# A change to a kernel

A Trainium2 kernel in raw Bass. Each change is traced through the code before it is run; then its result is given, and at the end why.

## The inputs

From the reference program:

~~~python
kernel_name = 'mk_prb_d1_jaxref_r8_e9d5bd'
_drawn_inputs = setup_inputs
def setup_inputs(seed: int=0):
    np.random.seed(seed)
    _w = jnp.asarray
    def _L0_attn_setup():
        import jax, jax.numpy as jnp
        import numpy as np
        EMB, KDIM, B, S = (128, 64, 8, 256)
        key = jax.random.key(seed)
        kx, kq, kk, kv1, kv2 = jax.random.split(key, 5)
        def xavier(k, shape):
            fan_in, fan_out = shape
            lim = (6.0 / (fan_in + fan_out)) ** 0.5
            return jax.random.uniform(k, shape, jnp.float32, -lim, lim)
        return {'x': jax.random.normal(kx, (B, S, EMB), jnp.float32), 'w_q': xavier(kq, (EMB, KDIM)), 'w_k': xavier(kk, (EMB, KDIM)), 'w_v1': xavier(kv1, (EMB, KDIM)), 'w_v2': xavier(kv2, (KDIM, EMB))}
    _L0_attn_in = _L0_attn_setup()
    def _L0_ffn_setup():
        import jax, jax.numpy as jnp
        import numpy as np
        E = 16
        H = 128
        F = 256
        TOP_K = 1
        B, S = (2, 128)
        key = jax.random.key(seed)
        ks = jax.random.split(key, 7)
        s = 0.02
        return {'hidden_states': jax.random.normal(ks[0], (B, S, H), jnp.float32), 'w_router': jax.random.normal(ks[1], (E, H), jnp.float32) * s, 'gate_up_proj': jax.random.normal(ks[2], (E, H, 2 * F), jnp.float32) * s, 'down_proj': jax.random.normal(ks[3], (E, F, H), jnp.float32) * s, 'w_gate': jax.random.normal(ks[4], (F, H), jnp.float32) * s, 'w_up': jax.random.normal(ks[5], (F, H), jnp.float32) * s, 'w_down': jax.random.normal(ks[6], (H, F), jnp.float32) * s}
    _L0_ffn_in = _L0_ffn_setup()
    _d = {'L0_attn_x': _L0_attn_in['x'], 'L0_attn_w_q': _L0_attn_in['w_q'], 'L0_attn_w_k': _L0_attn_in['w_k'], 'L0_attn_w_v1': _L0_attn_in['w_v1'], 'L0_attn_w_v2': _L0_attn_in['w_v2'], 'L0_ffn_w_router': _L0_ffn_in['w_router'], 'L0_ffn_gate_up_proj': _L0_ffn_in['gate_up_proj'], 'L0_ffn_down_proj': _L0_ffn_in['down_proj'], 'L0_ffn_w_gate': _L0_ffn_in['w_gate'], 'L0_ffn_w_up': _L0_ffn_in['w_up'], 'L0_ffn_w_down': _L0_ffn_in['w_down']}
    _x0 = _d['L0_attn_x']
    _d['L0_attn_x'] = jax.random.normal(jax.random.fold_in(jax.random.key(seed), 1), (4, 1024, 128), dtype=_x0.dtype)
    del _x0
    return _d
def setup_inputs(seed=0):
    import zlib
    import numpy as np
    out = dict(_drawn_inputs(seed))
    spreads = {}
    factors = {'L0_ffn_w_router': 8.0,
     'L0_ffn_gate_up_proj': 8.0,
     'L0_ffn_down_proj': 8.0,
     'L0_ffn_w_gate': 6.961,
     'L0_ffn_w_up': 6.905,
     'L0_ffn_w_down': 6.879}
    for name, (base, spread) in spreads.items():
        noise = np.random.default_rng([zlib.crc32(name.encode()), seed]).standard_normal(out[name].shape)
        drawn = base * np.exp(spread * noise) if base else spread * noise
        out[name] = jnp.asarray(drawn.astype(out[name].dtype))
    for name, factor in factors.items():
        out[name] = (out[name] * factor).astype(out[name].dtype)
    return out
~~~

## The kernel

This version passes the check below. Parts that the changes do not touch are left out, as marked.

~~~python
from contextlib import ExitStack
import numpy as np
import concourse.bass as bass
import concourse.mybir as mybir
from concourse.alu_op_type import AluOpType as ALU
ACT = mybir.ActivationFunctionType
AX = mybir.AxisListType
F32 = mybir.dt.float32
F32R = mybir.dt.float32r
BF16 = mybir.dt.bfloat16
I32 = mybir.dt.int32
U32 = mybir.dt.uint32
U16 = mybir.dt.uint16
P = 128
GT = 4
GC = GT * P
# ... lines 17 to 19 left out
def build(nc, x, w_small, w_gate_up, w_down, scratch, y_rows, out):
    B, S, EMB = x.shape
    NT = B * S // P
    NG = NT // GT
    BT = S // P
    BG = BT // GT
    NE, FE = w_down.shape[1], w_down.shape[2]
    KD = 64
    FC = FE // P
# ... lines 29 to 44 stand in the diff
        top = [(nc.sbuf_base + 31) // 32 * 32]
        def size(shape, dt):
# ... lines 47 to 50 left out
        def sb(name, shape, dt=F32):
            t = nc.alloc_sbuf_tensor_at(name, shape, dt, offset=top[0])
            top[0] += size(shape, dt)
            return t
# ... lines 55 to 66 left out
        vr_all = sb("vr_all", [P, NT, VR])
        weh = sb("weh", [P, NE, 2 * FE], F32R)
        we_raw = nc.alloc_sbuf_tensor_at("we_raw", [P, NE, 2 * FE], F32, offset=top[0])
# ... lines 70 to 75 stand in the diff
        onesb = sb("onesb", [P, P], BF16)
        chosen = sb("chosen", [P, P], BF16)
        per_row = sb("per_row", [P, P], BF16)
        starts_b = sb("starts_b", [P, NE], BF16)
        lastf = sb("lastf", [P, NE])
# ... lines 81 to 84 left out
        total, mean, diff, sq, m2, both, var, rstd = [sb(f"ln{i}", [P, BT]) for i in range(8)]
        minus_half = sb("minus_half", [P, GT])
        table_use = sb("table_use", [P, 1])
        highest, score = sb("highest", [P, NT]), sb("score", [P, NT])
# ... lines 89 to 103 left out
        k_raw = sb("k_raw", [P, S])
        k_hi, k_lo = sb("k_hi", [P, S], F32R), sb("k_lo", [P, S], F32R)
# ... lines 106 to 113 stand in the diff
                           + [(f"sg{c}", [P, GC], F32) for c in range(FC)]
                           + [(f"h{c}", [P, GC], F32) for c in range(FC)]
                           + [("hot_eq", [P, BT, NE], F32), ("hot_sel", [P, BT, NE], F32),
                              ("hot_first", [P, BT], F32), ("xt", [P, GC], F32)])
        xth, xtl, sg, h = a[:XB], a[XB:2 * XB], a[2 * XB:2 * XB + FC], a[2 * XB + FC:2 * XB + 2 * FC]
        hot_eq, hot_sel, hot_first, xt = a[2 * XB + 2 * FC:]
        h_last = [nc.alloc_sbuf_tensor_at(f"h_last{c}", [P, GC], F32, offset=at)
# ... lines 121 to 128 stand in the diff
                           + [(f"esg{q}", [P, 2, FE], F32) for q in range(2)]
                           + [(f"eh{q}", [P, 2, FE], F32) for q in range(2)]
                           + [(f"eht{q}", [P, 2, FC, P], F32) for q in range(2)])
# ... lines 132 to 137 left out
        big = [psum(f"big{n}", 2 * GC) for n in range(2)]
        mid = [psum(f"mid{n}", GC) for n in range(2)]
        acc = [psum(f"acc{n}", GC) for n in range(2)]
        def sem(name, n=None):
            if n is None:
                return ctx.enter_context(nc.semaphore(name))
            return [ctx.enter_context(nc.semaphore(f"{name}{i}")) for i in range(n)]
        x_group_loaded = sem("x_group_loaded", 2)
        x_loaded, we_loaded, wed_loaded = sem("x_loaded", B), sem("we_loaded", B), sem("wed_loaded")
        ws_loaded = sem("ws_loaded")
# ... lines 148 to 154 stand in the diff
        xth_ready, xtl_ready = sem("xth_ready", 2), sem("xtl_ready", 2)
        vr_done, vr_kept = sem("vr_done", 2), sem("vr_kept", 2)
        qk_done, qk_kept = sem("qk_done", 2), sem("qk_kept", 2)
        gu_done, sg_ready, h_ready = sem("gu_done", 2), sem("sg_ready", 2), sem("h_ready", 2)
        ffn_done, shared_added = sem("ffn_done"), sem("shared_added", 2)
        top_ready, tanh_ready, score_ready = sem("top_ready"), sem("tanh_ready"), sem("score_ready")
        hot_step, onehot_ready = sem("hot_step"), sem("onehot_ready")
        weh_ready, wel_ready = sem("weh_ready"), sem("wel_ready")
        tiles_summed, ranked, ranks_used = sem("tiles_summed"), sem("ranked"), sem("ranks_used")
        starts_step, table_step, counted = sem("starts_step"), sem("table_step"), sem("counted")
        slots_ready, experts_ready = sem("slots_ready"), sem("experts_ready")
        row_sent = sem("row_sent", FLY)
        raw_ready, q_hi_ready, q_lo_ready = sem("raw_ready"), sem("q_hi_ready"), sem("q_lo_ready")
        k_hi_ready, k_lo_ready, k_hi_pieces = sem("k_hi_ready"), sem("k_lo_ready"), sem("k_hi_pieces")
        s_done, max_ready, exp_done = sem("s_done"), sem("max_ready"), sem("exp_done")
        pt_done, pt_ready, pv_done = sem("pt_done"), sem("pt_ready"), sem("pv_done")
        rden_ready, att_added, out_written = sem("rden_ready"), sem("att_added", 2), sem("out_written")
        last_added = sem("last_added")
        xe_loaded, ids_kept, scores_kept = sem("xe_loaded", 2), sem("ids_kept"), sem("scores_kept")
        xet_done, xeh_ready, xel_ready = sem("xet_done"), sem("xeh_ready"), sem("xel_ready")
        egu_done, esg_ready, eh_ready = sem("egu_done"), sem("esg_ready"), sem("eh_ready")
        eht_done, eht_ready = sem("eht_done"), sem("eht_ready")
        ey_done, y_ready, y_sent = sem("ey_done"), sem("y_ready"), sem("y_sent", NY)
        y_back, y_summed, last_summed = sem("y_back", 2 * B), sem("y_summed"), sem("last_summed")
# ... lines 179 to 183 left out
        block = ctx.enter_context(nc.Block())
        def score_block(i):
# ... lines 186 to 193 stand in the diff
        def spread(ap, n):
            return ap[:, :, None].to_broadcast([ap.shape[0], ap.shape[1], n])
# ... lines 196 to 226 left out
        def _(sp):
# ... lines 228 to 235 left out
            sp.dma_start(ws_raw[:, :], w_small).then_inc(ws_loaded, 16)
            def load_weights(b):
                e = slice(b * EB, (b + 1) * EB)
# ... lines 239 to 244 stand in the diff
                load_weights(b)
            def load_raw(col):
                for half in range(2):
                    at_half = slice(half * KD, (half + 1) * KD)
                    sp.dma_start(q_raw[at_half, :], qk_all[0:KD, bass.ds(col, S)]).then_inc(raw_ready, 16)
                    sp.dma_start(k_raw[at_half, :], qk_all[KD:P, bass.ds(col, S)]
                                 ).then_inc(raw_ready, 16)
            def store(t):
                sp.dma_start(out_tiles[:, bass.ds(t, GT), :], res[:, bass.ds(t, GT), :]).then_inc(out_written, 16)
# ... lines 254 to 260 left out
            sp.dma_start(wed[:, :, :], w_down).then_inc(wed_loaded, 16)
# ... lines 262 to 270 left out
            sp.wait_ge(experts_ready, 1)
# ... lines 272 to 312 left out
        def _(pool):
# ... lines 314 to 358 left out
            def weights_lo(t):
                pool.wait_ge(weh_ready, ON_DVE + ((t + 1) * LOW_PIECE - 1) // (2 * FE) + 1)
                cols = slice(t * LOW_PIECE, (t + 1) * LOW_PIECE)
                experts = slice(ON_DVE, NE)
# ... lines 363 to 399 left out
            def last_keys_lo(first, stop, n):
                pool.wait_ge(k_hi_pieces, n)
                last = pool.tensor_tensor(k_lo[:, first:stop], k_raw[:, first:stop],
# ... lines 403 to 439 left out
        def _(dve):
# ... lines 441 to 451 left out
            def statistics_2(b, u=None):
                t, n0 = ln_tiles(b, u)
                dve.wait_ge(ln_step, n0 + (BT if u is None else GT))
                dve.tensor_tensor(total[:, t], mean_e[:, t], mean_o[:, t], ALU.add).then_inc(ln_step, 1)
                dve.tensor_tensor(diff[:, t], mean_e[:, t], mean_o[:, t], ALU.subtract).then_inc(ln_step, 1)
                dve.tensor_tensor(m2[:, t], m2_e[:, t], m2_o[:, t], ALU.add).then_inc(ln_step, 1)
            def statistics_3(b, u=None):
                t, n0 = ln_tiles(b, u)
                dve.wait_ge(ln_step, n0 + (BT if u is None else GT) + 3)
# ... lines 461 to 464 left out
            def statistics_4(b, u=None):
                t, n0 = ln_tiles(b, u)
                dve.wait_ge(ln_step, n0 + (BT if u is None else GT) + 5)
                dve.scalar_tensor_tensor(out=both[:, t], in0=sq[:, t], scalar=P / 4, in1=m2[:, t], op0=ALU.mult,
                                         op1=ALU.add).then_inc(ln_step, 1)
            def statistics_5(b, u=None):
                t, n0 = ln_tiles(b, u)
                dve.wait_ge(ln_step, n0 + (BT if u is None else GT) + 6)
                dve.tensor_scalar(var[:, t], both[:, t], 1.0 / P, EPS, ALU.mult, ALU.add).then_inc(var_ready, 1)
            def normalize(g):
# ... lines 475 to 477 left out
                for t in range(GT):
                    dve.tensor_scalar(flat(rows[:, bass.ds(t0 + t, 1), 0:P]), flat(res[:, bass.ds(t0 + t, 1), :]),
                                      mean[:, u * GT + t:u * GT + t + 1], rstd[:, u * GT + t:u * GT + t + 1],
                                      ALU.subtract, ALU.mult).then_inc(xn_ready[u], 1)
# ... lines 482 to 486 left out
            def hidden(g, c):
# ... lines 488 to 490 left out
                dve.tensor_tensor((h if g < NG - 1 else h_last)[c][:, :], sg[c][:, :], big[c][:, GC:2 * GC], ALU.mult).then_inc(h_ready[c], 1)
            def add_shared(g):
                b, u = g // 2, g % 2
                dve.wait_ge(ffn_done, FIRST + g + 1)
                r = flat(res[:, bass.ds(g * GT, GT), :])
# ... lines 496 to 503 stand in the diff
                t = bass.ds((2 * b + u) * GT, GT)
                dve.wait_ge(tanh_ready, 2 * b + u + 1)
                dve.tensor_scalar(rows[:, t, SCORE], score[:, t], 0.5, 0.5, ALU.mult, ALU.add).then_inc(score_ready, 1)
            def choose(b, part):
                t = bass.ds(b * BT, BT)
# ... lines 509 to 515 stand in the diff
                    dve.tensor_tensor(sel, eq, repeat(lastf[:, :], BT), ALU.mult).then_inc(hot_step, 1)
                if part == 2:
                    dve.wait_ge(hot_step, 3 * b + 2)
                    dve.tensor_reduce(first, sel, AX.X, ALU.max).then_inc(hot_step, 1)
                if part == 3:
                    dve.wait_ge(hot_step, 3 * b + 3)
                    dve.tensor_tensor(onehot[:, :, t].rearrange("p e t -> p t e"), sel, spread(first, NE),
                                      ALU.is_equal).then_inc(onehot_ready, 1)
# ... lines 524 to 530 left out
            statistics(0, range(GT, BT))
            for part in (statistics_2, statistics_3, statistics_4, statistics_5):
# ... lines 533 to 539 stand in the diff
            dve.wait_ge(x_loaded[1], 16)
            statistics(1, range(BT))
# ... lines 542 to 593 left out
            def split_q_lo(b, half):
                cols = slice(half * S // 2, (half + 1) * S // 2)
# ... lines 596 to 599 left out
            def split_k(b, half):
                cols = slice(half * S // 2, (half + 1) * S // 2)
# ... lines 602 to 629 left out
            def name_experts():
# ... lines 631 to 642 left out
                dve.scalar_tensor_tensor(out=step_experts[:, :], in0=pair_code[:, 0:NP + 2],
                                         scalar=float(1 << 2 * CODE), in1=pair_code[:, 2:NP + 4], op0=ALU.mult,
                                         op1=ALU.add).then_inc(experts_ready, 1)
# ... lines 646 to 671 left out
            def row_max(b, i):
                dve.wait_ge(s_done, FIRST + b * BT + i + 1)
                buf, at = score_block(i)
                dve.tensor_reduce(negmax[:, i:i + 1], buf[:, at:at + (i + 1) * P], AX.X, ALU.max,
                                  negate=True).then_inc(max_ready, 1)
# ... lines 677 to 681 left out
            def add_returned(g):
                tiles = slice(g * GT, (g + 1) * GT)
                if g < BG * (B - 1):
                    dve.wait_ge(att_added[g % BG], FIRST + g // BG + 1)
# ... lines 686 to 703 stand in the diff
                        in1=r, op0=ALU.mult, op1=ALU.add)
                    if last_half:
                        last.then_inc(last_added, 1)
                if not last_half:
                    last.then_inc(att_added[g], 1)
            def first_half(b, first):
                if first:
                    for i in range(BT - 2):
                        row_max(b, i)
                        if i == 1:
                            add_shared(NG - 3)
                        if i == GT:
# ... lines 716 to 724 stand in the diff
                if not first:
# ... lines 726 to 731 left out
            def second_half(b, following):
                if b == B - 1:
                    for g in DVE_ORDER[:BG]:
                        add_returned(g)
                if b == B - 2 and following is not None:
                    for i in range(GT, BT - 1):
                        row_max(following, i)
                    return
                sums(b)
                if following is None:
                    add_attention(b, 0)
                    if b == B - 1:
                        for g in DVE_ORDER[BG:-1]:
                            add_returned(g)
                    return
                split_k(following, 0)
                split_q_lo(following, 0)
                add_attention(b, 0)
                row_max(following, 0)
                split_q_lo(following, 1)
                row_max(following, 1)
                split_k(following, 1)
                for i in range(2, BT - 2):
                    row_max(following, i)
                    if i < BT - 3:
                        weights_lo(3 * b + i + 2)
# ... lines 758 to 769 left out
            def expert_hidden(p, q, m):
                dve.wait_ge(esg_ready, p + 1)
                n = used(p)
                for v in range(n):
                    last = dve.scalar_tensor_tensor(out=eh[q][:, v, :], in0=esg[q][:, v, :],
# ... lines 775 to 777 left out
                last.then_inc(eh_ready, 1)
# ... lines 779 to 791 left out
            def rows_lo(p, q):
                dve.wait_ge(xeh_ready, p + 1)
                n = used(p)
                dve.tensor_tensor(flat(xel[q][:, 0:n, :]), rows_at(p)[:, 0:n * P],
                                  flat(xeh[q][:, 0:n, :]).bitcast(F32), ALU.subtract).then_inc(xel_ready, 1)
# ... lines 797 to 809 left out
        def _(act):
            def keep_xt(g):
# ... lines 812 to 816 left out
                act.copy(xt[:, :], acc[u][:, :]).then_inc(xt_kept[u], 1)
# ... lines 818 to 820 left out
                act.copy(xth[g % XB][:, :], xt[:, :]).then_inc(xth_ready[u], 1)
# ... lines 822 to 830 stand in the diff
                act.copy(qk_all[:, g * GC:(g + 1) * GC], mid[1][:, :]).then_inc(qk_kept[u], 1)
            def gate(g, c):
                act.wait_ge(gu_done[c], g + 1)
                act.wait_ge(h_ready[c], FIRST + g)
                act.activation(sg[c][:, :], big[c][:, 0:GC], ACT.Silu).then_inc(sg_ready[c], 1)
            def score_tanh(g):
                t = slice(g * GT, (g + 1) * GT)
                act.wait_ge(top_ready, g + 1)
                act.activation(score[:, t], highest[:, t], ACT.Tanh, scale=0.5).then_inc(tanh_ready, 1)
            def weights_hi(e):
                act.wait_ge(we_loaded[e // EB], 16)
                act.copy(flat(weh[:, e:e + 1, :]), flat(we_raw[:, e:e + 1, :])).then_inc(weh_ready, 1)
# ... lines 843 to 854 left out
            def split_q_hi(b, half):
                cols = slice(half * S // 2, (half + 1) * S // 2)
                act.wait_ge(raw_ready, 64 * b + 64)
                act.wait_ge(s_done, FIRST + b * BT)
                act.mul(q_hl[:, cols], q_raw[:, cols], float(KD) ** -0.5).then_inc(q_hi_ready, 1)
            def load_table(function):
                act.activation(table_use[:, :], minus_half[:, 0:1], function)
# ... lines 862 to 870 stand in the diff
            keep_qk(0)
# ... lines 872 to 899 left out
            def exp(b, i):
                act.wait_ge(max_ready, b * BT + i + 1)
                if not (isinstance(b, int) and b == 0):
                    act.wait_ge(pt_done, FIRST + (b - 1) * STEPS + (i if i < GT else GT + i) + 1)
                act.wait_ge(rden_ready, FIRST + b)
                buf, at = score_block(i)
                act.activation(prob[i][:, 0:(i + 1) * P], buf[:, at:at + (i + 1) * P], ACT.Exp,
                               bias=negmax[:, i:i + 1], accum_out=den[:, i:i + 1]).then_inc(exp_done, 1)
            def rows_hi(p, q):
                act.wait_ge(xet_done, p + 1)
                n = used(p)
                act.copy(flat(xeh[q][:, 0:n, :]), rows_at(p)[:, 0:n * P]).then_inc(xeh_ready, 1)
# ... lines 912 to 919 stand in the diff
                        exp(b, i)
                    for n in range(GT):
                        keep_pt(b, n)
                        if n < GT - 1:
                            exp(b, GT + n + 1)
                elif b == B - 1:
                    keep_pt(b, 0)
                    keep_pt(b, 1)
                    exp(b, BT - 1)
                    keep_pt(b, 2)
# ... lines 930 to 940 stand in the diff
                    for n in range(GT + 1, LATER + 1):
                        keep_pt(b, n)
                    rows_hi(0, 0)
                    rows_hi(1, 1)
                    return
                if b == B - 2:
                    for n in range(LATER + 2, STEPS):
# ... lines 948 to 961 stand in the diff
                if p == 5:
                    split_q_hi(B - 1, 1)
            phase_c(first_half, second_half)
            load_table(ACT.Silu)
            def expert_gate(p, q, m, loop):
# ... lines 967 to 970 left out
                for v in range(n):
                    last = act.activation(esg[q][:, v, :], big[q][:, v * GC:v * GC + FE], ACT.Silu,
                                          scale=slot_score[:, m, v:v + 1])
                last.then_inc(esg_ready, 1)
            def keep_rows(p, q, sent, r=None):
# ... lines 976 to 981 left out
                act.copy(flat(y[r][:, 0:n, :]), acc[0][:, 0:n * P]).then_inc(y_ready, 1)
# ... lines 983 to 1008 left out
        def _(pe):
# ... lines 1010 to 1014 left out
            def small(a0, a1):
                return wsh[:, a0 - QK0:a1 - QK0], wsl[:, a0 - QK0:a1 - QK0]
            def warm_up(n):
                for _ in range(n):
# ... lines 1019 to 1026 stand in the diff
                    pe.wait_ge(xn_ready[u], b * GT + t + 1)
                    last = pe.transpose(acc[u][:, t * P:(t + 1) * P], rows[:, g * GT + t, 0:P], identf[:, :])
                last.then_inc(xt_done[u], 1)
# ... lines 1030 to 1038 stand in the diff
                b, u = g // 2, g % 2
                pe.wait_ge(xtl_ready[u], b + 1)
                pe.wait_ge(qk_kept[1 - u], FIRST + b + u)
                product(mid[1][:, :], small(QK0, QK0 + P), (xth[g % XB][:, :], xtl[g % XB][:, :])
                        ).then_inc(qk_done[u], 1)
            def gate_up(g, c, between=None):
                pe.wait_ge(h_ready[c], FIRST + g)
                for n, w0 in enumerate((GATE0, UP0)):
                    last = product(big[c][:, n * GC:(n + 1) * GC], small(w0 + c * P, w0 + (c + 1) * P),
                                   (xth[g % XB][:, :], xtl[g % XB][:, :]))
                    if between and n == 0:
                        between()
# ... lines 1051 to 1059 stand in the diff
                for t in range(GT):
                    for c in range(FC):
                        cols = slice(t * P, (t + 1) * P)
                        last = pe.matmul(acc[u][:, cols], (h if g < NG - 1 else h_last)[c][:, cols],
                                         ws_raw[:, DOWN0 + c * P:DOWN0 + (c + 1) * P], start=c == 0,
                                         stop=c == FC - 1)
                    if between and t == GT // 2 - 1:
# ... lines 1067 to 1079 stand in the diff
            project_qk(0)
            gate_up(0, 0)
# ... lines 1082 to 1093 left out
            def count():
                pe.wait_ge(const_made, CONSTS)
                pe.wait_ge(tiles_summed, 2)
                pe.wait_ge(qk_kept[1], FIRST + B)
                pe.matmul(mid[1][:, 0:NE], onesb[:, :], upto_tile[:, :, NT - 1], start=True, stop=True
# ... lines 1099 to 1105 stand in the diff
                pe.matmul(mid[0][:, :], per_row[:, :], spread(starts_b[:, :], NT), start=False, stop=True
                          ).then_inc(ranked, 1)
# ... lines 1108 to 1122 left out
            def experts(p, q):
                if q == 0:
                    word[0] = pe.value_load(words[0:1, bass.ds(p // 2, 1)])
                e = [pe.snap((word[0] >> (4 * q + n) * CODE) & (NE - 1)) for n in range(4)]
                return e[:2], e[2:]
            ahead = []
            def transpose_rows(p, q):
# ... lines 1130 to 1132 left out
                for v in range(used(p)):
                    last = pe.transpose(rows_at(p)[:, v * P:(v + 1) * P], xe[q][:, v, 0:P], identf[:, :])
                last.then_inc(xet_done, 1)
            def scores(b, i):
                if i % GT == 0:
                    pe.wait_ge(q_lo_ready, 2 * b + i // GT + 1)
                    pe.wait_ge(k_lo_ready, FIRST + 2 * b + i // GT + 1)
                if b == 0 and i < GT:
                    pe.wait_ge(h_ready[i // 2], FIRST + NG)
                if b == B - 1 and i < GT:
                    pe.wait_ge(eh_ready, NP - 1 + i // 2)
                pe.wait_ge(exp_done, FIRST + b * BT + (-1, -1, 0, 0, 2, 4, 5, 6)[i] if b or i > 1 else FIRST)
                buf, at = score_block(i)
                q = q_hl[:, i * P:(i + 1) * P]
                for k0 in range(0, (i + 1) * P, GC):
                    k1 = min(k0 + GC, (i + 1) * P)
                    dst = buf[:, at + k0:at + k1]
                    pe.matmul(dst, q, k_hi[:, k0:k1], start=True, stop=False)
                    if k1 == (i + 1) * P:
                        pe.matmul(buf[:, at + i * P:at + k1], identb[:, :], causal[:, :], start=False, stop=False)
                    last = pe.matmul(dst, q, k_lo[:, k0:k1], start=False, stop=True)
                last.then_inc(s_done, 1)
            def transposes(b, n):
                kb, c0 = block_of(n)
                g = 0 if n < GT else 1
                pe.wait_ge(pt_ready, FIRST + b * STEPS + max(n - 1, 0))
                if b == B - 2 and n == LATER + 1:
                    pe.wait_ge(xel_ready, NP)
                if b == B - 2 and n == LATER + 2:
                    pe.wait_ge(eht_ready, NP)
                for r in range(c0 // P, GT):
                    pe.wait_ge(exp_done, FIRST + b * BT + g * GT + r + 1)
                    last = pe.transpose(mid[n % 2][:, r * P:(r + 1) * P],
                                        prob[g * GT + r][:, kb * P:(kb + 1) * P], identf[:, :])
                last.then_inc(pt_done, 1)
            def weigh(b, n):
                kb, c0 = block_of(n)
                g = 0 if n < GT else 1
                if kb == 0:
                    pe.wait_ge(att_added[g], FIRST + b)
                    if b == 0:
                        pe.wait_ge(shared_added[g], FIRST + B)
# ... lines 1175 to 1239 stand in the diff
                    pe.wait_ge(xel_ready, p + 1)
                    pe.wait_ge(eh_ready, p - 1 if loop else max(p - 1, 0))
                w = [flat(m[:, bass.ds(e[v], 1), :]) for m in (weh, wel)]
                product(big[q][:, v * GC:(v + 1) * GC], (xeh[q][:, v, :], xel[q][:, v, :]), w
                        ).then_inc(egu_done, 1)
            def transpose_hidden(p, q):
                pe.wait_ge(eh_ready, p + 1)
                pe.wait_ge(eht_ready, p)
                for v in range(used(p)):
                    for c in range(FC):
                        n = v * FC + c
                        last = pe.transpose(mid[1][:, n * P:(n + 1) * P], eh[q][:, v, c * P:(c + 1) * P],
                                            identf[:, :])
                last.then_inc(eht_done, 1)
            def down(p, q, e):
# ... lines 1255 to 1258 left out
                for v in range(used(p)):
                    for c in range(FC):
                        last = pe.matmul(acc[0][:, v * P:(v + 1) * P], eht[q][:, v, c, :],
                                         flat(wed[:, bass.ds(e[v], 1), c * P:(c + 1) * P]), start=c == 0,
                                         stop=c == FC - 1)
                last.then_inc(ey_done, 1)
            def step(p, q):
                e, e_before = ahead.pop()
                if live(p, False):
                    for v in range(used(p)):
                        gate_up(p, q, v, e, False)
# ... lines 1270 to 1275 stand in the diff
                if live(p - 1, False):
                    transpose_hidden(p - 1, 1 - q)
# ... lines 1278 to 1293 left out
            phase_e(first_half, second_half)
CONSTS = 14
LOW_PIECE = 64
# ... lines 1297 to 1302 stand in the diff
ROUND = float(1 << 30)
CODE = 4
# ... lines 1305 to 1310 left out
LATER = 7
FLY = 4
FIRST = 1
def block_of(n):
    kb = n if n < GT else n - GT
    return kb, (kb if n < GT else max(kb - GT, 0)) * P
def kernel(L0_attn_x, L0_attn_w_q, L0_attn_w_k, L0_attn_w_v1, L0_attn_w_v2, L0_ffn_w_router,
           L0_ffn_gate_up_proj, L0_ffn_down_proj, L0_ffn_w_gate, L0_ffn_w_up, L0_ffn_w_down):
    import concourse.bacc as bacc
    from concourse.bass_utils import run_bass_kernel_spmd
    x = np.ascontiguousarray(L0_attn_x)
# ... lines 1322 to 1331 stand in the diff
    slot_tiles = n_tokens // P + E
    nc = bacc.Bacc("TRN2", target_bir_lowering=False, num_devices=1)
    arrays = {"x": x, "w_small": w_small, "w_gate_up": np.ascontiguousarray(gate_up),
              "w_down": np.ascontiguousarray(down)}
# ... lines 1336 to 1341 left out
~~~

## The check

Each version is built for the chip and then run in the instruction-level simulator with its race detector on. The run must end, and the outputs must be finite and agree with the reference within bounds. A version can fail by a data race, a semaphore race, a deadlock, NaN or inf, wrong values, a read of memory that it has not written, or a refusal by the build. The simulator fills memory that was never written with NaN and refuses most reads of bytes that still belong to an earlier tile.

## Change 1, to the kernel above

~~~diff
--- before.py
+++ after.py
@@ -29,16 +29,16 @@
     NS = scratch.shape[0] // P
     NP = NS // 2
     ID, SCORE, ROW = P, P + 1, P + 2
-    VR = P + NE
+    VR = KD + NE
     EB = NE // B
     assert (S - K_FIRST) % K_PIECE == 0
     assert (NE - ON_DVE) * 2 * FE == NT * LOW_PIECE and NP % 6 == 0 and NE == 1 << CODE and EMB == P and BG == 2 and FC == 2 and w_gate_up.shape[2] == GC
-    V10, QK0 = 0, VR
+    QK0 = VR
     GATE0 = QK0 + 2 * KD
     UP0 = GATE0 + FE
-    DOWN0 = UP0 + FE
-    V20 = DOWN0 + FC * P
-    WS = V20 + P
+    V20 = UP0 + FE
+    DOWN0 = V20 + P
+    WS = DOWN0 + FC * P
     assert w_small.shape[1] == WS
     STEPS = GT + 2 * GT
     with ExitStack() as ctx:
@@ -70,6 +70,7 @@
         wel = sb("wel", [P, NE, 2 * FE], F32R)
         wed = sb("wed", [P, NE, FE])
         identf = sb("identf", [P, P])
+        wv2 = sb("wv2", [P, P])
         identb = sb("identb", [P, P], BF16)
         causal = sb("causal", [P, P], BF16)
         before = sb("before", [P, P], BF16)
@@ -106,8 +107,8 @@
         negmax, den, rden = sb("negmax", [P, BT]), sb("den", [P, BT]), sb("rden", [P, BT])
         att_start = top[0]
         ws_raw = sb("ws_raw", [P, WS])
-        wsh = sb("wsh", [P, DOWN0 - QK0], F32R)
-        wsl = sb("wsl", [P, DOWN0 - QK0], F32R)
+        wsh = sb("wsh", [P, V20 - QK0], F32R)
+        wsl = sb("wsl", [P, V20 - QK0], F32R)
         xth_at = top[0]
         a, a_end = overlay(top[0], [(f"xth{n}", [P, GC], F32R) for n in range(XB)]
                            + [(f"xtl{n}", [P, GC], F32R) for n in range(XB)]
@@ -121,8 +122,9 @@
                   for c, at in enumerate((xth_at + (NG - 3) % XB * size([P, GC], F32),
                                           xth_at + (XB + (NG - 3) % XB) * size([P, GC], F32)))]
         c, c_end = overlay(att_start, [(f"prob{i}", [P, (i + 1) * P], F32) for i in PROB_ORDER]
-                           + [(f"pt{n}", [P, GC], F32) for n in range(2)])
-        prob, pt = [c[PROB_ORDER.index(i)] for i in range(BT)], c[BT:]
+                           + [(f"pt{n}", [P, GC], F32) for n in range(PTS)]
+                           + [(f"mixed{g}", [P, GC], F32) for g in range(BG)])
+        prob, pt, mixed = [c[PROB_ORDER.index(i)] for i in range(BT)], c[BT:BT + PTS], c[BT + PTS:]
         (rt_over,), b_end = overlay(c_end, [("rt_over", [1, NS, NE], F32)])
         d, d_end = overlay(rows_start, [(f"xeh{q}", [P, 2, P], F32R) for q in range(2)]
                            + [(f"xel{q}", [P, 2, P], F32R) for q in range(2)]
@@ -148,7 +150,9 @@
         blanked, scratch_blank = sem("blanked"), sem("scratch_blank")
         const_made, const_step = sem("const_made"), sem("const_step")
         ws_split, ws_hi = sem("ws_split"), sem("ws_hi")
-        v12_done, v12_kept = sem("v12_done"), sem("v12_kept")
+        wv2_loaded = sem("wv2_loaded")
+        mixed_kept, mixed_out = sem("mixed_kept", 2), sem("mixed_out", 2)
+        last_kept, last_out = sem("last_kept"), sem("last_out")
         ln_step, var_ready, rstd_ready = sem("ln_step"), sem("var_ready"), sem("rstd_ready")
         xn_ready, xt_done = sem("xn_ready", 2), sem("xt_done", 2)
         xt_kept = sem("xt_kept", 2)
@@ -186,8 +190,8 @@
             at = (i % 2) * GC if i < GT else 0
             return big[i // 2 if i < GT else i % 2], at
         def weighed(b, g, r):
-            if isinstance(b, int) and b == B - 1 and g == 1 and r > 0:
-                return big[(r - 1) // 2][:, (r - 1) % 2 * GC:(r - 1) % 2 * GC + P]
+            if b == B - 1 and g == 1:
+                return big[r // 2][:, r % 2 * GC:r % 2 * GC + P]
             return acc[g][:, r * P:(r + 1) * P]
         def flat(ap):
             return ap.rearrange("p a b -> p (a b)")
@@ -239,6 +243,7 @@
                 sp.dma_start(we_raw[:, e, :], w_gate_up[:, e, :]).then_inc(we_loaded[b], 16)
             sp.wait_ge(x_group_loaded[1], 16)
             load_x(1)
+            sp.dma_start(wv2[:, :], w_small[:, V20:V20 + P]).then_inc(wv2_loaded, 16)
             for b in range(B - 1):
                 if b < B - 2:
                     load_x(b + 2)
@@ -496,8 +501,8 @@
                 dve.tensor_tensor(r, acc[u][:, :], r, ALU.add).then_inc(shared_added[u], 1)
             def top_logit(g):
                 b, u = g // 2, g % 2
-                dve.wait_ge(vr_kept[u], FIRST + 2 * b + 2)
-                dve.tensor_reduce(highest[:, bass.ds(g * GT, GT)], vr_all[:, bass.ds(g * GT, GT), P:VR], AX.X,
+                dve.wait_ge(vr_kept[u], FIRST + b + 1)
+                dve.tensor_reduce(highest[:, bass.ds(g * GT, GT)], vr_all[:, bass.ds(g * GT, GT), KD:VR], AX.X,
                                   ALU.max).then_inc(top_ready, 1)
             def to_score(g):
                 b, u = g // 2, g % 2
@@ -509,7 +514,7 @@
                 eq, sel, first = hot_eq[:, :, :], hot_sel[:, :, :], hot_first[:, :]
                 if part == 0:
                     dve.wait_ge(top_ready, 2 * b + 2)
-                    dve.tensor_tensor(eq, vr_all[:, t, P:VR], spread(highest[:, t], NE), ALU.is_equal
+                    dve.tensor_tensor(eq, vr_all[:, t, KD:VR], spread(highest[:, t], NE), ALU.is_equal
                                       ).then_inc(hot_step, 1)
                 if part == 1:
                     dve.wait_ge(hot_step, 3 * b + 1)
@@ -533,7 +538,7 @@
                 part(0, 1)
             normalize(0)
             dve.wait_ge(ws_hi, 1)
-            dve.tensor_tensor(wsl[:, :], ws_raw[:, QK0:DOWN0], wsh[:, :].bitcast(F32), ALU.subtract
+            dve.tensor_tensor(wsl[:, :], ws_raw[:, QK0:V20], wsh[:, :].bitcast(F32), ALU.subtract
                               ).then_inc(ws_split, 1)
             normalize(1)
             xt_lo(0)
@@ -686,18 +691,21 @@
                 dve.wait_ge(y_back[g], 16)
                 dve.tensor_tensor(flat(res[:, tiles, :]), flat(res[:, tiles, :]), flat(expert_out[:, tiles, :]),
                                   ALU.add).then_inc(last_summed, 1)
+            def keep_mixed(b, g):
+                dve.wait_ge(pv_done, FIRST + b * STEPS + (STEPS if g else GT))
+                dve.tensor_copy(mixed[g][:, :], acc[g][:, :]).then_inc(mixed_kept[g], 1)
             def add_attention(b, g):
                 if b == B - 1:
                     dve.wait_ge(last_summed, DVE_ORDER.index(b * BG + g) + 1)
-                last_half = isinstance(b, int) and b == B - 1 and g == 1
+                last_half = b == B - 1 and g == 1
                 dve.wait_ge(rden_ready, FIRST + b + 1)
                 if not last_half:
-                    dve.wait_ge(pv_done, FIRST + b * STEPS + (STEPS if g else GT))
+                    dve.wait_ge(mixed_out[g], b + 1)
                 for t in range(GT):
                     if last_half and t == 1:
                         add_returned(DVE_ORDER[-1])
                     if last_half:
-                        dve.wait_ge(pv_done, FIRST + b * STEPS + 2 * GT + t + 1)
+                        dve.wait_ge(last_out, t + 1)
                     r = flat(res[:, bass.ds(b * BT + g * GT + t, 1), :])
                     last = dve.scalar_tensor_tensor(
                         out=r, in0=weighed(b, g, t), scalar=rden[:, g * GT + t:g * GT + t + 1],
@@ -716,9 +724,11 @@
                             add_shared(NG - 2)
                         if i == GT + 1:
                             add_shared(NG - 1)
+                if not first:
+                    keep_mixed(b - 1, 1)
                 if b == B - 1:
+                    row_max(b, BT - 1)
                     add_attention(b - 1, 1)
-                    row_max(b, BT - 1)
                     return
                 row_max(b, BT - 2)
                 row_max(b, BT - 1)
@@ -822,9 +832,7 @@
             def keep_logits(g):
                 b, u = g // 2, g % 2
                 act.wait_ge(vr_done[u], b + 1)
-                act.copy(vr_all[:, g * GT:g * GT + GT - 1, :],
-                         mid[0][:, 0:(GT - 1) * VR].rearrange("p (t n) -> p t n", n=VR)).then_inc(vr_kept[u], 1)
-                act.copy(flat(vr_all[:, g * GT + GT - 1:(g + 1) * GT, :]), acc[u][:, 0:VR]).then_inc(vr_kept[u], 1)
+                act.copy(flat(vr_all[:, g * GT:(g + 1) * GT, :]), mid[0][:, 0:GT * VR]).then_inc(vr_kept[u], 1)
             def keep_qk(g):
                 b, u = g // 2, g % 2
                 act.wait_ge(qk_done[u], b + 1)
@@ -862,9 +870,7 @@
             act.wait_ge(const_made, 1)
             load_table(ACT.Silu)
             act.wait_ge(ws_loaded, 16)
-            act.copy(wsh[:, :], ws_raw[:, QK0:DOWN0]).then_inc(ws_hi, 1)
-            act.wait_ge(v12_done, 1)
-            act.copy(ws_raw[:, V10:V10 + P], mid[1][:, 0:P]).then_inc(v12_kept, 1)
+            act.copy(wsh[:, :], ws_raw[:, QK0:V20]).then_inc(ws_hi, 1)
             keep_xt(0)
             keep_logits(0)
             keep_xt(1)
@@ -912,8 +918,15 @@
             def keep_pt(b, n):
                 _, c0 = block_of(n)
                 act.wait_ge(pt_done, FIRST + b * STEPS + n + 1)
-                act.wait_ge(pv_done, FIRST + b * STEPS + max(n - 1, 0))
-                act.copy(pt[n % 2][:, c0:GC], mid[n % 2][:, c0:GC]).then_inc(pt_ready, 1)
+                act.wait_ge(pv_done, FIRST + b * STEPS + n + 1 - PTS if b or n >= PTS else FIRST)
+                act.copy(pt[n % PTS][:, c0:GC], mid[n % 2][:, c0:GC]).then_inc(pt_ready, 1)
+            def keep_mixed(b, g):
+                act.wait_ge(pv_done, FIRST + b * STEPS + (STEPS if g else GT))
+                act.copy(mixed[g][:, :], acc[g][:, :]).then_inc(mixed_kept[g], 1)
+            def keep_last(r):
+                act.wait_ge(pv_done, FIRST + (B - 1) * STEPS + 2 * GT + r + 1)
+                cols = slice(r * P, (r + 1) * P)
+                act.copy(mixed[1][:, cols], acc[1][:, cols]).then_inc(last_kept, 1)
             def first_half(b, first):
                 if first:
                     for i in range(GT + 1):
@@ -930,11 +943,12 @@
                     keep_pt(b, 3)
                 else:
                     keep_pt(b, 0)
+                    keep_pt(b, 1)
                     exp(b, BT - 2)
-                    keep_pt(b, 1)
                     keep_pt(b, 2)
+                    keep_pt(b, 3)
                     exp(b, BT - 1)
-                    keep_pt(b, 3)
+                keep_mixed(b, 0)
                 keep_pt(b, GT)
             def second_half(b, following):
                 if b == B - 2 and following is None:
@@ -948,14 +962,27 @@
                         keep_pt(b, n)
                         exp(following, GT + n - LATER - 2)
                     return
-                if following is not None:
-                    split_q_hi(following, 0)
-                for n in range(GT + 1, STEPS):
-                    keep_pt(b, n)
-                    if following is not None and n > GT + 1:
-                        exp(following, n - GT - 2)
-                    if following is not None and n == GT + 2:
-                        split_q_hi(following, 1)
+                if following is None:
+                    for n in range(GT + 1, STEPS):
+                        keep_pt(b, n)
+                    for r in range(GT):
+                        keep_last(r)
+                    return
+                keep_pt(b, GT + 1)
+                split_q_hi(following, 0)
+                split_q_hi(following, 1)
+                keep_pt(b, GT + 2)
+                keep_pt(b, GT + 3)
+                exp(following, 0)
+                exp(following, 1)
+                keep_pt(b, 2 * GT)
+                exp(following, 2)
+                keep_pt(b, 2 * GT + 1)
+                exp(following, 3)
+                keep_pt(b, 2 * GT + 2)
+                keep_pt(b, 2 * GT + 3)
+                exp(following, GT)
+                exp(following, GT + 1)
             def between(p):
                 if p == 3:
                     split_q_hi(B - 1, 0)
@@ -1019,8 +1046,6 @@
                     pe.transpose(mid[0][:, 0:P], identf[:, :], identf[:, :])
             def transpose_x(g):
                 b, u = g // 2, g % 2
-                if b == 1:
-                    pe.wait_ge(vr_kept[u], FIRST + 2)
                 if b > 1:
                     pe.wait_ge(shared_added[u], FIRST + b - 1)
                 for t in range(GT):
@@ -1030,9 +1055,9 @@
             def project_logits(g):
                 b, u = g // 2, g % 2
                 pe.wait_ge(xt_kept[u], b + 1)
-                pe.wait_ge(vr_kept[1 - u], FIRST + 2 * (b + u))
+                pe.wait_ge(vr_kept[1 - u], FIRST + b + u)
                 for t in range(GT):
-                    dst = mid[0][:, t * VR:(t + 1) * VR] if t < GT - 1 else acc[u][:, 0:VR]
+                    dst = mid[0][:, t * VR:(t + 1) * VR]
                     last = pe.matmul(dst, xt[:, t * P:(t + 1) * P], ws_raw[:, 0:VR], start=True, stop=True)
                 last.then_inc(vr_done[u], 1)
             def project_qk(g):
@@ -1051,9 +1076,7 @@
                 last.then_inc(gu_done[c], 1)
             def down(g, between=None):
                 b, u = g // 2, g % 2
-                if g + 2 < NG:
-                    pe.wait_ge(vr_kept[u], FIRST + 2 * b + 4)
-                else:
+                if g + 2 >= NG:
                     pe.wait_ge(shared_added[u], FIRST + b)
                 for c in range(FC):
                     pe.wait_ge(h_ready[c], FIRST + g + 1)
@@ -1067,13 +1090,10 @@
                         between()
                 last.then_inc(ffn_done, 1)
             pe.wait_ge(const_made, 2)
-            warm_up(18)
-            pe.wait_ge(ws_loaded, 16)
-            pe.matmul(mid[1][:, 0:P], ws_raw[0:KD, V10:V10 + P], ws_raw[0:KD, V20:V20 + P], start=True, stop=True
-                      ).then_inc(v12_done, 1)
+            warm_up(20)
             transpose_x(0)
             warm_up(6)
-            pe.wait_ge(v12_kept, 1)
+            pe.wait_ge(ws_loaded, 16)
             project_logits(0)
             transpose_x(1)
             pe.wait_ge(ws_split, 1)
@@ -1099,7 +1119,7 @@
                           ).then_inc(counted, 1)
             def rank():
                 pe.wait_ge(starts_step, 4)
-                pe.wait_ge(vr_kept[1], FIRST + 2 * B)
+                pe.wait_ge(vr_kept[1], FIRST + B)
                 pe.matmul(mid[0][:, :], before[:, :], flat(onehot[:, :, :]), start=True, stop=False)
                 pe.matmul(mid[0][:, :], onesb[:, :], flat(upto_tile[:, :, :]), start=False, stop=False)
                 pe.matmul(mid[0][:, :], chosen[:, :], flat(onehot[:, :, :]), start=False, stop=False)
@@ -1175,65 +1195,103 @@
                     if b == B - 1:
                         pe.wait_ge(y_ready, NP)
                 pe.wait_ge(pt_ready, FIRST + b * STEPS + n + 1)
-                v = flat(vr_all[:, bass.ds(b * BT + kb, 1), 0:P])
-                for r in range(c0 // P, GT):
-                    cols = slice(r * P, (r + 1) * P)
-                    own_bank = isinstance(b, int) and b == B - 1 and g == 1
-                    last = pe.matmul(weighed(b, g, r), pt[n % 2][:, cols], v, start=kb == 0 and (r == 0 or own_bank),
-                                     stop=True, skip_group_check=True)
-                last.then_inc(pv_done, 1)
+                half = kb % 2 * KD
+                pe.matmul(acc[g][half:half + KD, c0:GC], flat(vr_all[:, b * BT + kb:b * BT + kb + 1, 0:KD]),
+                          pt[n % PTS][:, c0:GC], start=kb < 2, stop=True, skip_group_check=True
+                          ).then_inc(pv_done, 1)
+            def to_output(b, g, r):
+                keys = KD if g == 0 and r == 0 else P
+                return pe.matmul(weighed(b, g, r), mixed[g][0:keys, r * P:(r + 1) * P], wv2[0:keys, :], start=True,
+                                 stop=True, skip_group_check=True)
+            def outputs(b, g):
+                if b == 0 and g == 0:
+                    pe.wait_ge(wv2_loaded, 16)
+                pe.wait_ge(mixed_kept[g], b + 1)
+                for r in range(GT):
+                    last = to_output(b, g, r)
+                last.then_inc(mixed_out[g], 1)
+            def last_output(r):
+                pe.wait_ge(last_kept, r + 1)
+                to_output(B - 1, 1, r).then_inc(last_out, 1)
             def first_half(b, first):
-                if b == 0:
+                if first:
                     down(NG - 2)
                     for i in range(GT + 1):
                         scores(b, i)
                     down(NG - 1, lambda: scores(b, GT + 1))
                     pe.wait_ge(ranks_used, 1)
-                if b == B - 1:
                     transposes(b, 0)
-                    for n in range(GT):
-                        transposes(b, n + 1)
+                    scores(b, GT + 2)
+                    transposes(b, 1)
+                    scores(b, BT - 1)
+                else:
+                    transposes(b, 0)
+                    transposes(b, 1)
+                    if b < B - 1:
+                        scores(b, BT - 1)
+                    else:
+                        outputs(b - 1, 1)
+                transposes(b, 2)
+                transposes(b, 3)
+                for n in range(GT):
+                    weigh(b, n)
+                if not first and b < B - 1:
+                    outputs(b - 1, 1)
+            def second_half(b, following):
+                if b == B - 2 and following is not None:
+                    scores(following, GT)
+                    transposes(b, LATER + 2)
+                    scores(following, GT + 1)
+                    transposes(b, LATER + 3)
+                    transposes(b, LATER + 4)
+                    scores(following, GT + 2)
+                    for n in range(LATER + 1, STEPS):
                         weigh(b, n)
+                    scores(following, BT - 1)
                     return
-                transposes(b, 0)
-                if not first:
-                    scores(b, BT - 1)
-                if first:
-                    scores(b, GT + 2)
-                for n in range(GT):
-                    transposes(b, n + 1)
-                    if first and n == 0:
-                        scores(b, GT + 3)
-                    weigh(b, n)
-            def second_half(b, following):
-                if b == B - 2 and following is None:
-                    for n in range(GT, LATER):
-                        transposes(b, n + 1)
-                        if n == LATER - 1:
-                            pe.wait_ge(experts_ready, 1)
-                            ahead.append(experts(0, 0))
-                        weigh(b, n)
+                transposes(b, GT)
+                transposes(b, GT + 1)
+                outputs(b, 0)
+                transposes(b, GT + 2)
+                transposes(b, GT + 3)
+                if b == B - 2:
+                    pe.wait_ge(experts_ready, 1)
+                    ahead.append(experts(0, 0))
                     transpose_rows(0, 0)
+                    weigh(b, GT)
+                    weigh(b, GT + 1)
+                    pe.wait_ge(pt_ready, FIRST + b * STEPS + GT + 3)
                     transpose_rows(1, 1)
                     return
-                if b == B - 2:
-                    for n in range(LATER, STEPS):
-                        if LATER < n < STEPS - 1:
-                            transposes(b, n + 1)
-                        if n > LATER:
-                            weigh(b, n)
-                        if n < LATER + 3:
-                            scores(following, GT + n - LATER)
-                    scores(following, BT - 1)
+                if following is None:
+                    weigh(b, GT)
+                    weigh(b, GT + 1)
+                    transposes(b, GT + 4)
+                    transposes(b, GT + 5)
+                    weigh(b, GT + 2)
+                    weigh(b, GT + 3)
+                    transposes(b, GT + 6)
+                    transposes(b, GT + 7)
+                    for n in range(2 * GT, STEPS):
+                        weigh(b, n)
+                    for r in range(GT):
+                        last_output(r)
                     return
-                for n in range(GT, STEPS):
-                    if n + 1 < STEPS:
-                        transposes(b, n + 1)
-                    if following is not None and n > GT + 1:
-                        scores(following, n - GT - 1)
+                scores(following, 0)
+                for n in range(GT, 2 * GT):
                     weigh(b, n)
-                    if following is not None and n == GT + 1:
-                        scores(following, 0)
+                scores(following, 1)
+                scores(following, 2)
+                transposes(b, 2 * GT)
+                transposes(b, 2 * GT + 1)
+                scores(following, 3)
+                scores(following, GT)
+                transposes(b, 2 * GT + 2)
+                transposes(b, 2 * GT + 3)
+                for n in range(2 * GT, STEPS):
+                    weigh(b, n)
+                scores(following, GT + 1)
+                scores(following, GT + 2)
             phase_c(first_half, second_half)
             def gate_up(p, q, v, e, loop):
                 if v == 0:
@@ -1270,6 +1328,7 @@
                 if p + 1 < NP + 2:
                     ahead.append(experts(p + 1, 1 - q))
                 if p == NP - 1:
+                    weigh(B - 2, LATER - 1)
                     weigh(B - 2, LATER)
                 if live(p - 2, False):
                     down(p - 2, q, e_before)
@@ -1297,6 +1356,7 @@
 ON_DVE = 12
 LAST_STORES = ((0, GT - 1), (GT - 1, GT))
 HIGH_FROM = (0, 3, 6, 9, 10)
+PTS = 4
 PROB_ORDER = (0, 1, 2, 7, 3, 4, 5, 6)
 XB = 3
 CHOSEN = float(1 << 20)
@@ -1322,10 +1382,10 @@
     F = L0_ffn_w_down.shape[1]
     E = L0_ffn_down_proj.shape[0]
     w_down = np.transpose(L0_ffn_w_down).reshape(F // P, P, P).transpose(1, 0, 2).reshape(P, F)
-    w_v1t, w_v2 = (np.concatenate([w, w], axis=0) for w in (np.transpose(L0_attn_w_v1), L0_attn_w_v2))
+    w_v2 = np.concatenate([L0_attn_w_v2, L0_attn_w_v2], axis=0)
     w_small = np.ascontiguousarray(np.concatenate([
-        w_v1t, np.transpose(L0_ffn_w_router), L0_attn_w_q, L0_attn_w_k, np.transpose(L0_ffn_w_gate),
-        np.transpose(L0_ffn_w_up), w_down, w_v2], axis=1))
+        L0_attn_w_v1, np.transpose(L0_ffn_w_router), L0_attn_w_q, L0_attn_w_k, np.transpose(L0_ffn_w_gate),
+        np.transpose(L0_ffn_w_up), w_v2, w_down], axis=1))
     gate_up = np.transpose(L0_ffn_gate_up_proj, (1, 0, 2))
     down = np.reshape(L0_ffn_down_proj, (E, F // P, P, P)).transpose(2, 0, 1, 3).reshape(P, E, F)
     n_tokens = x.shape[0] * x.shape[1]
~~~

### Trace

1. The hunks, in order.
- `VR = KD + NE` = 80; `w_small` columns: v1 and router 0:80, QK0 80, GATE0 208, UP0 464, V20 720, DOWN0 848, WS 1104.
- New `wv2` [P,P], loaded by SP on `wv2_loaded`.
- `wsh`/`wsl` end at V20.
- Overlay at `att_start`: four `pt`, two `mixed`.
- New semaphores `mixed_kept`, `mixed_out`, `last_kept`, `last_out`.
- `weighed` for b=3, g=1 uses `big[r//2]` for all r.
- DVE: `vr_kept` counts one per group; logits at KD:VR; `keep_mixed(b-1,1)`; `add_attention` waits `mixed_out`/`last_out`.
- ACT: one copy in `keep_logits`; v12 block removed; `keep_pt` four deep; `keep_mixed(b,0)`, `keep_last`; reordered halves.
- PE: waits on `vr_kept` removed in `transpose_x` and `down`; `weigh` writes `acc[g]` halves; `to_output`, `outputs`, `last_output`; reordered halves; extra `weigh(B-2, LATER-1)`.
- Host: new column order.

2. Layout. Host widths 64+16+64+64+256+256+128+256 = 1104 = WS. `V20-QK0` = 640, equal to the old `DOWN0-QK0` (784-144). GT·VR = 320 fits the bank `mid[0]`. `wv2` is an SP DMA, fp32 to fp32, legal. It lies outside the overlay and `outputs(0,0)` waits 16 on it.

3. Overlay. The c overlay grows by 8 KiB per partition (prob 18432 B, pt 8192, mixed 4096 = 30720). `ws_raw`+`wsh`+`wsl` = 4416+2560+2560 = 9536 B. PROB_ORDER puts prob0,1,2,7 in 7168 B, prob3 to 9216, prob4 to 11776, the rest over xth/xtl (to 21824), then sg0, sg1, h0, h1 (to 30016), hot tiles. `down(NG-1)` reads ws_raw DOWN0 = bytes 3392..4416, under prob7 (3072..7168); the old range was 3136..4160, also prob7, which is why the host puts `w_down` last. `exp(0,7)` needs `max_ready` 8, from `scores(0,7)`, issued on PE after `down(NG-1)`; matmuls complete in program order by the Trainium skill's TensorE page. `pt` spans 18432..26624, `mixed` 26624..30720, over xtl, sg, h, hot_eq and the start of hot_sel. `keep_pt(0,0)` follows `transposes(0,0)`, behind both `down` calls and `ranks_used`. `down(NG-2)` reads `h`, `down(NG-1)` reads `h_last`; both come before. The space total cannot be formed.

4. `vr_kept` counts. One increment per group: after group 2b+u the value is FIRST+b+1. `top_logit` waits FIRST+b+1; `project_logits(g)` waits `vr_kept[1-u]` FIRST+b+u, the copy of group g-1 out of `mid[0]`; `rank` waits FIRST+4. All match.

5. Removed waits in phase A. Is `acc[u]` still guarded? `down(g)` writes `acc[u]` after `transpose_x(g+2)` filled it; ACT's `keep_xt(g+2)` must have read it. The old wait covered logits of g+2, which imply `project_logits(g+2)` was issued before `down(g)`, or at least not blocked by it. That matmul waits `xt_kept[u]` b+2. If it sat after `down(g)` the old wait would have deadlocked PE, so the wait precedes `down(g)` on PE: closed. `transpose_x` at b=1 overwrites `acc[u]` after `keep_xt(u)`; `project_logits(u)` waited `xt_kept[u]` 1. Lines 1082–1093 are left out; the printed start shows `project_logits(0)` early. The old v12 wait on `ws_loaded` is kept before `project_logits(0)`.

6. `weigh` arithmetic. Output [64, c0:GC] at partitions 0 or 64; even key blocks sum in 0:64, odd in 64:128; `wv2` is w_v2 stacked twice, so `to_output` adds the halves. g=0: kb0 cols 0:512 start, kb1 cols 128:512 start, kb2 256:512, kb3 384:512. The Trainium skill's PSUM page says `first_mm` clears bits only on the written quadrants, so kb1's start leaves kb0's sum alone. g=1: kb0, kb1 start at c0=0; kb4 c0=0, kb5 128. Sums are right.

7. `keep_mixed(b,0)` copies all of `acc[0]`, including partitions 64:128, cols 0:128, which `weigh` never writes. Were those bytes written? Phase A transposes and `down` wrote `acc[0]` in full, later `outputs(b,0)` too, so the data are finite and stale. `keys = KD` for g=0, r=0 keeps them out of the product. Their last reader/writer is ordered through `att_added`/`shared_added` waits and `pv_done`.

8. `outputs(b,g)` overwrites `acc[g]` after `mixed_kept[g]` b+1. Four starts in one bank, no accumulation, data stay. `add_attention` reads after `mixed_out`; next `weigh` kb0 waits `att_added[g]` FIRST+b. Rewriting `mixed[g]` for b+1 waits `pv_done` of a later `weigh`, which itself waited `att_added`, hence `mixed_out`. `mixed_kept[1]` gets 3 increments (b=0,1,2), matching waits 1..3. For b=3: `keep_mixed(2,1)`, `row_max(3,7)`, `add_attention(2,1)` on DVE; PE `outputs(2,1)` follows `transposes(3,1)`; `scores(3,7)` was issued earlier. No cycle.

9. `keep_pt` wait: `pv_done` ≥ FIRST+12b+n-3 means weigh n-4 done, the last reader of `pt[n%4]`; 12 is a multiple of 4. `transposes` n waits `pt_ready` for n-2. PE order b=0: T0..T3, W0..3, T4, T5, outputs, T6, T7, scores(1,0), W4..7. `keep_pt(4)` needs W0, `keep_pt(7)` W3, `keep_pt(8)` W4: all issued before. T4 needs all `exp(b,4..7)`; ACT does exp 6, 7 inside first_half before `keep_mixed`. `scores(1,0)` needs `q_lo_ready`, after `split_q_hi(1,0)`, placed after `keep_pt(5)`; DVE's `split_q_lo` precedes `add_attention(0,0)`. It resolves.

10. Following batch. `exp(1,i)` waits `pt_done` step i (i<4) or 4+i. `exp(1,4)` needs T8, `exp(1,5)` T9, issued. `scores(1,3)` needs exp(1,0), `scores(1,4)` exp(1,1), `scores(1,5)` exp(1,3), `scores(1,6)` exp(1,4); ACT reaches these after `keep_pt(11)`, needing T11 and W7, both earlier on PE than `scores(1,5)` and `scores(1,6)`. `scores(b,7)` needs exp(b,5), done. `exp(1,6)` needs `row_max(1,6)`, behind `keep_mixed(0,1)`, needing W11 of batch 0, issued before. `max_ready` order is unchanged.

11. b=2 before the experts. ACT keeps 5,6,7, then `rows_hi`. PE: T4..T7, `transpose_rows(0,0)`, W4, W5, wait `pt_ready` FIRST+24+7 (keep 6), `transpose_rows(1,1)`. `rows_at` is left out. The wait fits `mid[0]` (T6) for p=1, while p=0 precedes with T7's wait on keep 5 only. If p=0 used `mid[0]` or `mid[1]`, T6/T7 would be unread; in the old order W6 gave keep 6 before both, T7 unkept, so neither is `mid[1]`. `transposes` at LATER+1 (`mid[0]`) waits `xel_ready` NP, so odd p uses `mid[0]`, consistent with p=1; p=0's bank is not printed. `acc[1]` holds W4, W5 through the expert phase. `acc[0]` is read by `add_attention(2,0)`; the waits of expert `down` are left out. W6, W7 at p=NP-1 keep `pv_done` in order; `pt[2]`, `pt[3]` are not under the d overlay at `rows_start`.

12. b=2 after, and last. T9 needs keep 7, T10 keep 8, T11 keep 9; ACT does keep 9, exp(3,4); `scores(3,6)` waits exp(3,4). Fine; keep 8 and T8 are in left-out lines. `keep_last(r)` waits W(8+r), but W(9+r) writes the same bank `acc[1]`: a bank collision? W8 partitions 0:64, W9 64:128 cols 128:, while ACT reads all 128 partitions cols 0:128. ACT reaches `keep_last(0)` after `keep_pt(11)`, and W9..W11 may then still run. `keep_last(0)` waits only for W8. W9 to W11 write the same bank and quadrants at other columns, which the PSUM page names a collision even at disjoint columns. The old code gave r>0 their own banks for exactly this reason.

13. Forecast. Counts, layout and order close. The open fault is step 12: ScalarE reads `acc[1]` unordered against `weigh(3,9..11)` writing that bank; `keep_pt(11)` orders only W7. A PSUM bank conflict is expected first.

Verdict before the run: it fails with a data race (chance of passing: 22 in 100).

### Result

The version failed with a data race.

~~~text
PsumBankConflict: PSUM bank conflict (core 0): Activation READ(acc1) and the earlier PE WRITE(acc1) both use PSUM bank 7, partitions 0-31, and nothing orders them: the earlier instruction is PE instruction #1002 and engine Activation is only synchronized with PE instructions through #1000.
Prior Instruction I-5338 :  PE Matmult wait:S[pt_ready]>=48 out=[dt.float32@acc1_set+256:[[512, 64], [1, 256]]] in=[dt.float32@pt2_134_set+256:[[512, 128], [1, 256]], dt.float32@vr_all_53_set+2400:[[2560, 128], [1, 64]]] start_tensor_calc=False stop_tensor_calc=True tile_size=(128, 64) tile_position=(0, 0)  update:S[pv_done]++1
Current Instruction I-2387 : ACT TensorCopy wait:S[pv_done]>=46 out=[dt.float32@mixed1_137_set:[[512, 128], [1, 128]]] in=[dt.float32@acc1_set:[[512, 128], [1, 128]]]  update:S[last_kept]++1
~~~

## Trying a fix

Step 12 names it: `keep_last(0)` waits `pv_done` 46, which is `weigh(3, 8)`, PE #1000. The prior write, #1002 with `pt_ready` 48, is `weigh(3, 10)` into `acc1`+256, bank 7. Every `keep_last` must wait for `weigh(3, 11)`, `FIRST + B * STEPS` = 49.

~~~diff
--- before.py
+++ after.py
@@ -925,5 +925,5 @@
                 act.copy(mixed[g][:, :], acc[g][:, :]).then_inc(mixed_kept[g], 1)
             def keep_last(r):
-                act.wait_ge(pv_done, FIRST + (B - 1) * STEPS + 2 * GT + r + 1)
+                act.wait_ge(pv_done, FIRST + B * STEPS)
                 cols = slice(r * P, (r + 1) * P)
                 act.copy(mixed[1][:, cols], acc[1][:, cols]).then_inc(last_kept, 1)
~~~

At 49 no PE write to `acc[1]` remains: `last_output` writes `big`, in four separate banks. `weigh(3, 11)` needs only `keep_pt(3, 11)`, which ACT issues before `keep_last`, so no cycle arises, and PE issues `last_output(0)` after that `weigh` anyway. Both `keep_mixed` versions already wait for the last write of their bank. The remaining risk is a hidden fault in the tail or in the values, which had not been compared. Chance of passing: 82 in 100.

The patched version passed the check.

The run confirms that `FIRST + B * STEPS` closes the conflict and that nothing hidden followed in the tail or the values; the patched version was not run on a chip. The patch cures the fault. It gives up the overlap of the first three `keep_last` copies with the later `weigh` calls, and keeps the four copies and their `last_kept` counts.

## Why change 1 failed

The rule comes from the Trainium skill's page "PSUM — Partial Sum Buffer": two engines must be kept apart by bank and quadrant, not by address. Before the change the early reads were safe because `weighed` sent tiles r > 0 to `big`. A chip would be harmed whenever the accesses overlap: that page reports `PSUM_COLLISION` even at disjoint columns, and mostly wrong data for colliding readers.

The trace in hindsight. Step 12 decided it by the right cause; the message names W10 of the three writes it listed. Step 10 has false claims. "`scores(1,3)` needs exp(1,0)": the table entry is 0, so the wait is FIRST+8, met by `exp(0,7)`. "ACT reaches these after `keep_pt(11)`": `exp(1,1)` comes before `keep_pt(8)` and `exp(1,3)` before `keep_pt(10)`; of those listed only `exp(1,4)` follows it. Steps 5, 11 and the start of 12 rested on left-out lines, and step 11 guessed the banks of `rows_at`. The patched version keeps those lines and the larger overlay, so these doubts and the space question close for the build and the simulator. No second fault was named.

To carry over. When a change gathers matmul outputs that had separate PSUM banks into one bank, recheck every reader that starts early on finished columns: each matmul into that bank and quadrant must be ordered either before the read or after it, not just the matmuls into the columns that are read. Here nothing made the later `weigh` calls wait for the copy, so the copy's wait had to cover the last of them.
